# Transformer block: windowed attention, then top-two routing to eight experts

A Trainium2 kernel in raw Bass, and a series of changes to it. Each change is traced through the code, then its result is given.

The kernel takes eight sequences of 1024 tokens through layer norm, 16-head attention over a 64-wide window, a residual add, a second layer norm and a top-two router, then runs eight experts over the gathered slots. Each engine has its own function in the block and its own queue, and hand-counted semaphores order them. The vector engine adds the bias to each finished tile in `leave`, which fills the two-slot buffer `xbias`, and the sync engine stores one pair of tiles per `put_out`. Routed rows are staged in `send_rows`, except the last sequence's, which go straight from `rows_sb`, and scattered by gpsimd into `slots_dram`. After the last store and scatter, the expert loops load slots, compute, and add gated results into `out` with indirect DMAs.

## The inputs

The reference program's inputs, by name, type and shape:

~~~text
L0_attn_x: float32 [8, 1024, 128]
L0_attn_Wq: float32 [128, 128]
L0_attn_Wk: float32 [128, 128]
L0_attn_Wv: float32 [128, 128]
L0_attn_Wo: float32 [128, 128]
L0_ffn_w_router: float32 [128, 8]
L0_ffn_w1: float32 [8, 128, 512]
L0_ffn_w2: float32 [8, 512, 128]
L0_ffn_bias: float32 [1, 1, 128]
~~~

## The kernel

This version passes the check below. Parts that the changes do not touch are left out, as marked.

~~~python
import concourse.bass as bass
from concourse import mybir
from contextlib import ExitStack
F32 = mybir.dt.float32
F32R = mybir.dt.float32r
BF16 = mybir.dt.bfloat16
I32 = mybir.dt.int32
U32 = mybir.dt.uint32
ALU = mybir.AluOpType
ACT = mybir.ActivationFunctionType
AX = mybir.AxisListType
BATCH, SEQ, D = 8, 1024, 128
H, DH, WIN = 16, 8, 64
E, TOPK, F = 8, 2, 512
T = BATCH * SEQ
CAP = TOPK * T // E
P = 128
NTILE = T // P
TILES = SEQ // P
PAIRS = TILES // 2
NPAIR = NTILE // 2
BLK = WIN
HP = H // 2
QUADS = 4
HQ = H // QUADS
HALF = P // 2
UNIT = 2 * 512
STRIP = 32
ROW = D + E + 1
SPP = CAP // P
NEG = -1.0e30
EPS = 1e-5
MAGIC = float(0x5F3759DF)
LOWEST = -104.0
FC = F // P
START = 2
CHUNKS = SPP // 4
ADDED = 16 * 4 * CHUNKS // 2
LN_STEPS = 15
ROUTE_STEPS = 2 + 10 + 3 + 6
COUNTS_READ = 2 + 10 + 3 + 2
MASKS = 19
LATE = 25
def moe_block_kernel(nc, x, wq, wk, wv, wo, w_router, w1, w2, bias, out):
    ctx = ExitStack()
    with ctx:
        def sb(name, shape, dt=F32):
            return ctx.enter_context(nc.sbuf_tensor(name, shape, dt))
        def ps(name, shape):
            return ctx.enter_context(nc.psum_tensor(name, shape, F32))
        def sem(name):
            return ctx.enter_context(nc.semaphore(name))
        slots_dram = nc.dram_tensor("slots_dram", (E * CAP, ROW), F32, kind="Internal").ap()
# ... lines 54 to 114 left out
        with nc.sbuf_tensor("empty_rows", [P, SPP, ROW], F32) as empty_rows:
# ... lines 116 to 123 left out
        o_ps = ps("o_ps", [P, 512])
        proj_ps = ps("proj_ps", [P, 512])
        tail_ps = ps("tail_ps", [P, 512])
        ATT, LOGITS, COUNTS, MAXIMA = 128, 256, 256, 384
        hidden_ps = [sT_ps[:, i // 2, i % 2, :] for i in range(FC)]
        slotsT_ps = u_ps[:, :]
        y_ps = [o_ps, proj_ps]
        ld_qkv = sem("ld_qkv")
        ld_w = sem("ld_w")
        ld_x = [sem(f"ld_x{i}") for i in range(2)]
        c_pool = sem("c_pool")
        c_dve = sem("c_dve")
        d_ln = sem("d_ln")
        d_route = sem("d_route")
        d_rden = sem("d_rden")
        d_hi = sem("d_hi")
        d_hl = sem("d_hl")
        d_groups = sem("d_groups")
        d_init = sem("d_init")
        s_ln = sem("s_ln")
        s_xn = sem("s_xn")
        s_xnT = sem("s_xnT")
        s_xnT_sb = sem("s_xnT_sb")
        s_qk = sem("s_qk")
        s_k_sb = sem("s_k_sb")
# ... lines 149 to 196 left out
        block = ctx.enter_context(nc.Block())
        @block.sync
        def _(sp):
            xr = x.rearrange("b (s p) d -> p (b s) d", p=P)
            sp.dma_start(x_sb[:, 0:16, :], xr[:, 0:16, :]).then_inc(ld_x[0], 16)
            for src, dst in ((wq, wq_sb), (wk, wk_sb), (wv, wv_sb)):
                sp.dma_start(dst[:, :], src).then_inc(ld_qkv, 16)
            sp.dma_start(wr_sb[:, :], w_router).then_inc(ld_w, 16)
            sp.wait_ge(s_xn, 1)
            wo4 = wo.rearrange("(j two d) n -> two j d n", two=2, d=DH)
            for two in range(2):
                for j in range(HP):
                    sp.dma_start(wo_sb[(two * HP + j) * DH:(two * HP + j + 1) * DH, :], wo4[two, j]).then_inc(ld_w, 16)
            sp.dma_start(bias_sb[:, :], bias.rearrange("a b d -> (a b) d").to_broadcast([P, D])).then_inc(ld_w, 16)
            sp.dma_start(x_sb[:, 16:NTILE, :], xr[:, 16:NTILE, :]).then_inc(ld_x[1], 16)
            sp.wait_ge(c_pool, LATE)
            for e in range(E):
                sp.dma_start(slots_dram[e * CAP:(e + 1) * CAP, :].rearrange("(p j) w -> p (j w)", p=P),
                             empty_rows[:, :, :].rearrange("p j w -> p (j w)")).then_inc(d_init, 16)
            sp.dma_start(out[T:T + CAP, :].rearrange("(p j) w -> p j w", p=P),
                         empty_rows[:, :, 0:D]).then_inc(d_init, 16)
            out_tiles = out[0:T, :].rearrange("(t p) d -> p t d", p=P)
            def put_out(n):
                sp.wait_ge(s_xbias, 2 * n + 2)
                sp.dma_start(out_tiles[:, bass.ds(2 * n, 2), :],
                             xbias[:, bass.ds(n % 2, 1)].rearrange("p o s d -> p (o s) d")).then_inc(s_out, 16)
            def stage(g):
                sp.wait_ge(s_slot, g + 1)
                sp.dma_start(send_rows[:, :, :], rows_sb[:, :, :]).then_inc(s_send, 16)
            def load_weights(e, r):
                sp.dma_start(w1_sb[:, r:r + 1, :], w1_e[:, bass.ds(e, 1), :]).then_inc(ld_e[r], 16)
                sp.dma_start(w2_sb[:, r:r + 1, :, :], w2_e[:, bass.ds(e, 1)]).then_inc(ld_e[r], 16)
            w1_e = w1.rearrange("e h f -> h e f")
            w2_e = w2.rearrange("e (c p) h -> p e c h", p=P)
            def sequence(b, first=False):
                for p in range(PAIRS):
                    if not (first and p == 0):
                        put_out(b * PAIRS + p - 1)
                if not first:
                    stage(b - 1)
# ... lines 237 to 243 left out
            def load_slots(e, r):
                for c in range(CHUNKS):
                    sp.dma_start(xg[:, r:r + 1, 4 * c:4 * c + 4, :].rearrange("p o j w -> p o (j w)"),
                                 slots_e[:, bass.ds(e, 1), 4 * c * ROW:4 * (c + 1) * ROW]).then_inc(ld_g[r][c], 16)
            sp.wait_ge(s_out, 16 * NPAIR)
            sp.wait_ge(d_init, 16 * (E + 1))
            sp.wait_ge(s_scat, 16 * TOPK * NTILE)
            load_slots(0, 0)
            load_slots(1, 1)
            with sp.Fori(1, E // 2) as ee:
                for r in range(2):
                    sp.wait_ge(f_y, CHUNKS * (2 * ee - 1 + r))
                    sp.sem_inc(s_turn_sp, 1)
                    load_weights(2 * ee + r, r)
                    for i in range(2):
                        sp.wait_ge(f_add[i], ADDED * (2 * ee - 1 + r))
                        sp.sem_inc(s_turn_sp, 1)
                    load_slots(2 * ee + r, r)
        @block.gpsimd
        def _(pool):
            pool.memset(ident[:, :], 0.0).then_inc(c_pool, 1)
            pool.memset(headmask[:, :], float(DH) ** -0.5).then_inc(c_pool, 1)
            pool.memset(window[:, :, :], 0.0).then_inc(c_pool, 1)
            pool.memset(before[:, :], 1.0).then_inc(c_pool, 1)
# ... lines 268 to 270 left out
            pool.affine_select(out=headmask[:, :], in_=headmask[:, :], compare_op=ALU.is_ge, fill=0.0, base=0,
                               pattern=[[-DH, H]], channel_multiplier=1).then_inc(c_pool, 1)
            pool.wait_ge(c_pool, 6)
            pool.affine_select(out=headmask[:, :], in_=headmask[:, :], compare_op=ALU.is_ge, fill=0.0,
                               base=DH - 1, pattern=[[DH, H]], channel_multiplier=-1).then_inc(c_pool, 1)
            for half in range(2):
                rows = slice(half * BLK, half * BLK + BLK)
                pool.wait_ge(c_pool, 7 + 6 * half)
                for w in range(3):
                    if w == 0:
                        pool.memset(window[rows, w, 0:BLK], NEG).then_inc(c_pool, 1)
                    else:
                        pool.affine_select(out=window[rows, w, 0:BLK], in_=window[rows, w, 0:BLK],
# ... lines 284 to 289 left out
            def late_constants():
                pool.affine_select(out=before[:, :], in_=before[:, :], compare_op=ALU.is_gt, fill=0.0, base=0,
                                   pattern=[[1, P]], channel_multiplier=-1).then_inc(c_pool, 1)
                pool.memset(empty_rows[:, :, :], 0.0).then_inc(c_pool, 1)
                pool.iota(rows_sb[:, :, ROW - 1].bitcast(I32), pattern=[[P, TILES]], base=-SEQ,
                          channel_multiplier=1).then_inc(c_pool, 1)
                pool.iota(erank[:, :], pattern=[[-1, E]], base=E, channel_multiplier=0,
                          allow_small_or_imprecise_dtypes=True).then_inc(c_pool, 1)
                pool.iota(eslot[:, :], pattern=[[CAP, E]], base=0, channel_multiplier=0,
                          allow_small_or_imprecise_dtypes=True).then_inc(c_pool, 1)
                pool.wait_ge(c_pool, LATE - 1)
                pool.iota(empty_rows[:, :, ROW - 1].bitcast(I32), pattern=[[1, SPP]], base=T,
                          channel_multiplier=SPP).then_inc(c_pool, 1)
            def send(rows, tiles):
                for j in tiles:
                    for k in range(2):
                        pool.indirect_dma_start(
                            out=slots_dram,
                            out_offset=bass.IndirectOffsetOnAxis(ap=slot_id[:, k, j:j + 1].bitcast(U32), axis=0),
                            in_=rows[:, j, :],
                            in_offset=None, bounds_check=E * CAP - 1, oob_is_err=False).then_inc(s_scat, 16)
            def sends(b, t):
                if t == 1:
                    pool.wait_ge(s_send, START + 16 * (b - 1))
                    pool.sem_inc(s_turn_pool, 1)
                if 1 <= t < 5:
                    send(send_rows, range(2 * t - 2, 2 * t))
                if t == 6:
                    pool.wait_ge(s_scat, 16 * TOPK * TILES * (b - 1))
                    pool.sem_inc(s_sent, 1)
            late_constants()
            pool.wait_ge(d_init, 16 * (E + 1))
            for b in range(2, BATCH):
                for t in range(TILES):
                    sends(b, t)
            pool.wait_ge(s_send, START + 16 * (BATCH - 1))
            pool.sem_inc(s_turn_pool, 1)
            send(send_rows, range(TILES))
            pool.wait_ge(s_scat, 16 * TOPK * TILES * (BATCH - 1))
            pool.sem_inc(s_sent, 1)
            pool.wait_ge(s_slot, BATCH)
            pool.sem_inc(s_turn_pool, 1)
            send(rows_sb, range(TILES))
            def add_results(ee, r):
                for c in range(CHUNKS):
                    pool.wait_ge(f_y_sb, 2 + (2 * ee + r) * CHUNKS + c + 1)
                    pool.sem_inc(s_turn_pool, 1)
                    pool.wait_ge(d_init, 16 * (E + 1))
                    for k in range(4):
                        pool.indirect_dma_start(
# ... lines 340 to 343 left out
                            in_offset=None, bounds_check=T + CAP - 1, oob_is_err=True,
                            compute_op=ALU.add).then_inc(f_add[c % 2], 16)
                pool.wait_ge(f_add[0], ADDED * (2 * ee + r + 1))
                pool.sem_inc(s_turn_pool, 1)
                pool.wait_ge(f_add[1], ADDED * (2 * ee + r + 1))
                pool.sem_inc(f_added, 1)
            pool.wait_ge(s_out, 16 * NPAIR)
            with pool.Fori(0, E // 2) as ee:
                for r in range(2):
                    add_results(ee, r)
        @block.scalar
        def _(act):
            def normed(n):
                b, p = n // PAIRS, n % PAIRS
                act.wait_ge(s_ln, 1 if b == 0 else max(b, 2))
                if n >= 2:
                    act.wait_ge(s_xnT, n - 1)
                for s in range(2):
                    last = nc.scalar.activation(xn[:, p % 2, s, :], x_sb[:, 2 * n + s, :], ACT.Identity,
# ... lines 363 to 365 left out
            def normed_again(b, h):
                act.wait_ge(s_ln, b + 2)
                act.wait_ge(s_send, START + 16 * (b - 1))
                for t in range(4 * h, 4 * h + 4):
                    last = nc.scalar.activation(rows_sb[:, t, 0:D], x_sb[:, (b - 1) * TILES + t, :], ACT.Identity,
                                                bias=ln2[:, t:t + 1], scale=rs_y[:, t:t + 1])
                last.then_inc(s_xn2, 1)
            def normed_T(n, p):
                act.wait_ge(s_xnT, n + 1)
                nc.scalar.copy(xnT[:, BLK + p * 2 * P:BLK + (p + 1) * 2 * P], proj_ps[:, 0:2 * P]).then_inc(s_xnT_sb, 1)
            def query_key(n, p):
                act.wait_ge(s_qk, n + 1)
                if n >= 2:
                    act.wait_ge(s_fill, 4 * n - 4)
                for h in range(HQ):
                    nc.scalar.activation(qbd[:, p % 2, :, :, h, :].rearrange("p s b q -> p (s b) q"),
                                         proj_ps[:, 0:2 * P].rearrange("p (c q) -> p c q", q=BLK), ACT.Copy,
                                         scale=quadmask[:, h:h + 1])
                nc.scalar.copy(kT[:, BLK + p * 2 * P:BLK + (p + 1) * 2 * P],
                               proj_ps[:, 2 * P:4 * P]).then_inc(s_k_sb, 1)
            def values(n, p):
                act.wait_ge(s_v, n + 1)
                def put(out_rows, rows, ring, first, count, tile):
                    out_v = v_sb[out_rows, ring, first:first + 2 * count - 1:2, :, 0:2 * DH]
                    in_v = proj_ps[rows, tile * P:(tile + count) * P].rearrange("p (t j c) -> p t j c", t=count, c=2 * DH)
                    return nc.scalar.activation(out_v, in_v, ACT.Copy)
# ... lines 392 to 394 left out
                put(low, high, p, 2, 1, 0)
                put(low, high, (p + 1) % PAIRS, 0, 1, 1).then_inc(s_v_sb, 1)
            def exps(g, gp):
                act.wait_ge(s_scoresT, 2 * g + gp + 1)
                nc.scalar.activation(probsT[:, gp].rearrange("p b k h q -> p (b k h q)"),
                                     sT_ps[:, gp].rearrange("p b c -> p (b c)"), ACT.Exp).then_inc(s_exp, 1)
            def weighted_out(g):
                act.wait_ge(s_pv, 2 * g + 2)
                nc.scalar.copy(u_sb[:, :, :].rearrange("p i q -> p (i q)"), u_ps[:, :]).then_inc(s_u, 1)
            def context_T(g):
                act.wait_ge(s_ctxT, g + 1)
                nc.scalar.copy(ctxT[:, :], tail_ps[:, 0:P]).then_inc(s_ctxT_sb, 1)
            def normed_again_T(b, h, bank=o_ps):
                act.wait_ge(s_xn2T, 2 * (b - 1) + h + 1)
                nc.scalar.copy(xn2T[:, h, :], bank[:, :]).then_inc(s_xn2T_sb, 1)
            def gate_exps(g):
                act.wait_ge(s_shift, g + 1)
                nc.scalar.activation(r_ex[:, :, :], r_sh[:, :, :], ACT.Exp).then_inc(s_rexp, 1)
            def slot(b, t, first=False, last=False):
                g = b * TILES + t
                if t == 5 and not first:
                    normed_again_T(b, 0)
                exps(g, 0)
                if t == 7 and not first:
                    gate_exps(b - 1)
                if not (first and t == 0):
                    weighted_out(g - 1)
                if t % 2 == 0 and (t < 4 or not last):
                    normed_T(b * PAIRS + (t + 4) // 2, (t + 4) // 2 % PAIRS)
                if t % 2 == 1 and (t < 5 or not last):
                    query_key(b * PAIRS + (t + 3) // 2, (t + 3) // 2 % PAIRS)
                if t == 4 and not first:
                    normed_again(b, 0)
                if t == 5 and not first:
                    normed_again_T(b, 1)
                exps(g, 1)
                if t == 4 and not first:
                    normed_again(b, 1)
                if t % 2 == 1 and (t < 7 or not last):
                    values(b * PAIRS + (t + 1) // 2, (t + 1) // 2 % PAIRS)
                if t == 0 or t in (4, 6) and not last:
                    normed(b * PAIRS + (t + 6) // 2)
                if t == 3 and not last:
                    normed(b * PAIRS + 4)
                if not (first and t == 0):
                    context_T(g - 1)
            normed(0)
            normed(1)
            normed_T(0, 0)
            act.wait_ge(c_dve, 1)
            query_key(0, 0)
            act.wait_ge(c_dve, 2)
            values(0, 0)
            normed_T(1, 1)
            query_key(1, 1)
            normed(2)
            for t in range(TILES):
                slot(0, t, first=True)
            for b in range(1, BATCH - 1):
                for t in range(TILES):
                    slot(b, t)
            for t in range(TILES):
                slot(BATCH - 1, t, last=True)
            weighted_out(NTILE - 1)
            context_T(NTILE - 1)
            normed_again_T(BATCH, 0, proj_ps)
            normed_again_T(BATCH, 1)
            gate_exps(BATCH - 1)
            def slots_hi(q, c):
                act.wait_ge(f_xT, q + 1)
                nc.scalar.activation(xT_hl[:, c % 2, 0, :], slotsT_ps, ACT.Copy).then_inc(f_xT_hi, 1)
            def experts(ee, last=False):
                for c in range(2 * CHUNKS):
                    q = ee * 2 * CHUNKS + c
                    for f in range(FC):
                        act.wait_ge(f_h, q * FC + f + 1)
                        nc.scalar.activation(hT[:, c % 2, f, :], hidden_ps[f], ACT.Gelu_apprx_tanh).then_inc(f_gelu, 1)
                    if not (last and c == 2 * CHUNKS - 1):
                        slots_hi(q + 1, c + 1)
# ... lines 474 to 478 left out
        def _(dve):
            class Chain:
                def __init__(self, done, base):
                    self.done, self.base, self.steps = done, base, 0
                def mark(self, instruction):
                    instruction.then_inc(self.done, 1)
                    self.steps += 1
                def wait(self):
                    dve.wait_ge(self.done, self.base + self.steps)
            def tile_stats(at, tile):
                return nc.vector.bn_stats(stats[:, at, :], x_sb[:, bass.ds(tile, 1), :].rearrange("p o d -> p (o d)"))
            def norms(chain, lo, hi, steps):
                m, v, y, a, d = mean[:, lo:hi], veps[:, lo:hi], rs_y[:, lo:hi], rs_a[:, lo:hi], diff[:, lo:hi]
                for step in steps:
                    chain.wait()
                    if step == 1:
                        nc.vector.tensor_tensor(out=m, in0=stats[:, lo:hi, 1], in1=stats[:, lo:hi, 4], op=ALU.add)
                        nc.vector.tensor_tensor(out=v, in0=stats[:, lo:hi, 2], in1=stats[:, lo:hi, 5], op=ALU.add)
                        chain.mark(nc.vector.tensor_tensor(out=d, in0=stats[:, lo:hi, 1], in1=stats[:, lo:hi, 4],
                                                           op=ALU.subtract))
                    elif step == 2:
                        nc.vector.tensor_scalar(m, m, 0.5, None, ALU.mult)
                        nc.vector.tensor_scalar(v, v, 1.0 / D, EPS, ALU.mult, ALU.add)
                        chain.mark(nc.vector.scalar_tensor_tensor(out=d, in0=d, scalar=0.25, in1=d,
                                                                  op0=ALU.mult, op1=ALU.mult))
                    elif step == 3:
                        chain.mark(nc.vector.tensor_tensor(out=v, in0=v, in1=d, op=ALU.add))
                    elif step == 4:
                        chain.mark(nc.vector.tensor_scalar(rs_i[:, lo:hi], v.bitcast(I32), 1, None,
                                                           ALU.logical_shift_right))
                    elif step == 5:
                        chain.mark(nc.vector.tensor_scalar(y.bitcast(I32), rs_i[:, lo:hi], -1.0, MAGIC, ALU.mult, ALU.add))
                    elif step % 3 == 0:
                        chain.mark(nc.vector.scalar_tensor_tensor(out=a, in0=y, scalar=-0.5, in1=y,
                                                                  op0=ALU.mult, op1=ALU.mult))
                    elif step % 3 == 1:
                        chain.mark(nc.vector.tensor_tensor(out=a, in0=a, in1=v, op=ALU.mult))
                    else:
                        chain.mark(nc.vector.scalar_tensor_tensor(out=y, in0=a, scalar=1.5, in1=y,
                                                                  op0=ALU.add, op1=ALU.mult))
            def keep_norms(chain, lo, seq):
                chain.wait()
                nc.vector.scalar_tensor_tensor(out=ln1[:, seq % 2, 0, :], in0=mean[:, lo:lo + TILES], scalar=-1.0,
                                               in1=rs_y[:, lo:lo + TILES], op0=ALU.mult, op1=ALU.mult)
                return nc.vector.tensor_copy(ln1[:, seq % 2, 1, :], rs_y[:, lo:lo + TILES])
            def part_max(u):
                dve.wait_ge(s_fill, u + 1)
                nc.vector.tensor_reduce(kmax[:, u % 2, :], sT_ps[:, u % 2].rearrange("p b (c q) -> p (b c) q", q=32),
                                        AX.X, ALU.max, apply_transpose=True).then_inc(s_kmax, 1)
            def shifts(u):
                dve.wait_ge(s_maxT, u + 1)
                nc.vector.tensor_reduce(negmax[:, :], tail_ps[:, MAXIMA:MAXIMA + P].rearrange("p (k q) -> p q k", q=32),
                                        AX.X, ALU.max, negate=True).then_inc(s_negmax, 1)
                dve.wait_ge(s_negmax, u + 1)
                nc.vector.tensor_copy(negmax_hi[:, :], negmax[:, :]).then_inc(d_hi, 1)
                dve.wait_ge(d_hi, u + 1)
                nc.vector.scalar_tensor_tensor(out=negmax_hl[:, :], in0=negmax_hi[:, :], scalar=lowrow[:, 0:1],
                                               in1=negmax[:, :], op0=ALU.mult, op1=ALU.add).then_inc(d_hl, 1)
                dve.wait_ge(d_hl, u + 1)
                nc.vector.tensor_tensor(out=moving[:, u % 2, :, :],
# ... lines 539 to 541 left out
            def normalise(g):
                dve.wait_ge(s_uT, g + 1)
                o = o_ps[:, :].rearrange("p (j c) -> p j c", c=STRIP)
                nc.vector.reciprocal(rden[:, :], o[:, :, 2 * DH]).then_inc(d_rden, 1)
                dve.wait_ge(d_rden, g + 1)
                for par in range(2):
                    q = slice(par * BLK, (par + 1) * BLK)
                    last = nc.vector.tensor_tensor(out=ctx_sb[q, :, par, :].rearrange("p b (j d) -> p b j d", d=DH),
                                                   in0=o[q, :, par * DH:(par + 1) * DH].rearrange("p (b j) d -> p b j d", b=2),
                                                   in1=rden[q, :].rearrange("p (b j) -> p b j", b=2).unsqueeze(3).to_broadcast([BLK, 2, HP, DH]),
                                                   op=ALU.mult)
                last.then_inc(s_ctx, 1)
            def residual(g):
                dve.wait_ge(s_att, g + 1)
                t = x_sb[:, bass.ds(g, 1), :].rearrange("p o d -> p (o d)")
                nc.vector.tensor_tensor(out=t, in0=tail_ps[:, ATT:ATT + D], in1=t, op=ALU.add).then_inc(s_x2, 1)
            def leave(g):
                n = g // 2
                if g % 2 == 0 and n >= 1:
                    dve.wait_ge(s_out, 16 * n)
                nc.vector.tensor_tensor(out=xbias[:, n % 2, g % 2, :], in0=x_sb[:, g, :], in1=bias_sb[:, :],
                                        op=ALU.add).then_inc(s_xbias, 1)
            def logits(b):
                dve.wait_ge(s_lg, b)
                nc.vector.tensor_copy(logits_sb[:, :, :].rearrange("p t e -> p (t e)"),
                                      tail_ps[:, LOGITS:LOGITS + TILES * E]).then_inc(s_lg_sb, 1)
            def pick(chain, k, part):
                rank = erank[:, :].unsqueeze(1).to_broadcast([P, TILES, E])
                over_e = r_m[:, :].unsqueeze(2).to_broadcast([P, TILES, E])
                chain.wait()
                if part == "others":
                    chain.mark(nc.vector.scalar_tensor_tensor(out=r_pos[:, :, :], in0=r_oh[:, 0, :, :], scalar=-1.0e9,
                                                              in1=r_sh[:, :, :], op0=ALU.mult, op1=ALU.add))
                elif part == "largest":
# ... lines 576 to 588 left out
            def shift(chain, g, part):
# ... lines 590 to 597 left out
                else:
                    chain.wait()
                    nc.vector.tensor_scalar(r_sh[:, :, :], r_sh[:, :, :], LOWEST, None, ALU.max).then_inc(s_shift, 1)
                    dve.wait_ge(s_shift, g + 1)
            def gates(chain, g, part):
                if part == 0:
                    chain.wait()
                    nc.vector.tensor_tensor(out=r_sel[:, 0:TILES, :], in0=r_oh[:, 0, :, :], in1=r_oh[:, 1, :, :],
                                            op=ALU.add).then_inc(s_sel, 1)
                elif part == 1:
                    ids = rows_sb[:, :, ROW - 1].bitcast(I32)
                    dve.wait_ge(s_send, START + 16 * g)
                    nc.vector.tensor_scalar(ids, ids, float(SEQ), None, ALU.add)
                    dve.wait_ge(s_rexp, g + 1)
# ... lines 612 to 620 left out
            def positions(chain, g, part):
                if part == 0:
                    dve.wait_ge(s_pos, g + 1)
                    pos = tail_ps[:, COUNTS:COUNTS + (TILES + 1) * E].rearrange("p (t e) -> p t e", e=E)
                    chain.mark(nc.vector.tensor_tensor(out=r_pos[:, :, :], in0=pos[:, 0:TILES, :],
                                                       in1=r_cnt[:, :].unsqueeze(1).to_broadcast([P, TILES, E]),
                                                       op=ALU.add))
                    chain.wait()
                    chain.mark(nc.vector.tensor_tensor(out=r_cnt[:, :], in0=pos[:, TILES, :], in1=r_cnt[:, :],
                                                       op=ALU.add))
                    return
                chain.wait()
                if part == 1:
                    chain.mark(nc.vector.tensor_scalar(r_t[:, :, :], r_pos[:, :, :], float(CAP), float(1 << 20),
                                                       ALU.is_ge, ALU.mult))
                elif part == 2:
                    chain.mark(nc.vector.tensor_tensor(out=r_pos[:, :, :], in0=r_pos[:, :, :], in1=r_t[:, :, :], op=ALU.add))
                elif part == 3:
                    chain.mark(nc.vector.tensor_tensor(out=r_pos[:, :, :], in0=r_pos[:, :, :],
                                                       in1=eslot[:, :].unsqueeze(1).to_broadcast([P, TILES, E]), op=ALU.add))
                elif part == 4:
                    for k in range(2):
                        last = nc.vector.tensor_tensor(out=r_oh[:, k, :, :], in0=r_oh[:, k, :, :], in1=r_pos[:, :, :],
                                                       op=ALU.mult)
                    chain.mark(last)
                else:
                    dve.wait_ge(s_sent, START + g)
                    for k in range(2):
                        last = nc.vector.tensor_reduce(slot_id[:, k, :], r_oh[:, k, :, :], AX.X, ALU.max)
                    last.then_inc(s_slot, 1)
            nc.vector.memset(kT[:, 0:BLK], 0.0)
            nc.vector.memset(xnT[:, 0:BLK], 0.0)
            for i, free in enumerate((s_send, s_sent, f_added)):
                nc.vector.memset(scratch[:, i:i + 1], 0.0).then_inc(free, START)
            nc.vector.memset(scratch[:, 15:16], 0.0).then_inc(f_y_sb, 2)
            dve.wait_ge(ld_x[0], 16)
# ... lines 657 to 660 left out
            norms(chain, 0, TILES, range(1, LN_STEPS))
            keep_norms(chain, 0, 0).then_inc(s_ln, 1)
            dve.wait_ge(c_pool, 7)
            nc.vector.tensor_reduce(quadmask[:, :], headmask[:, :].rearrange("p (g h) -> p h g", g=QUADS),
                                    AX.X, ALU.add)
            nc.vector.tensor_tensor(out=onehot[:, :], in0=ident[:, 0:BLK], in1=ident[:, BLK:P],
                                    op=ALU.add).then_inc(c_dve, 1)
            for b in range(2):
                half = slice(b * HALF, (b + 1) * HALF)
# ... lines 670 to 679 left out
            nc.vector.memset(r_sel[:, TILES, :], 0.0)
            nc.vector.memset(v_sb[0:BLK, 0, 0, :, 0:2 * DH], 0.0)
            nc.vector.memset(r_cnt[:, :], 0.0).then_inc(c_dve, 1)
            part_max(0)
            shifts(0)
            def gap(b, t, half, chain, first):
                g = b * TILES + t
                if half == 1 and not (first and t < 2):
                    dve.wait_ge(s_x2, g - 1)
                    done = tile_stats((t - 2) % TILES, g - 2)
                    if t == 1:
                        chain.mark(done)
                    leave(g - 2)
                if first and t < 2:
                    if t == 1 and half == 0:
                        dve.wait_ge(ld_x[1], 16)
                        dve.wait_ge(ld_w, 16 * 18)
                    for i in range(4 * half, 4 * half + 4):
                        done = tile_stats(t * TILES + i, (1 + t) * TILES + i)
                    if t == 1 and half == 1:
                        chain.mark(done)
                elif t < 2 and half == 0 and b + 2 < BATCH:
                    tile_stats(TILES + 6 + t, (b + 2) * TILES + 6 + t)
                elif t >= 2 and half == 1 and b + 3 < BATCH:
                    tile_stats(TILES + t - 2, (b + 3) * TILES + t - 2)
            def fill(b, t, half, chain, route, old_route, first=False):
                ahead = b + 2 < BATCH
                hi = 2 * TILES if ahead else TILES
                if (t, half) == (2, 0):
                    if not first:
                        dve.wait_ge(s_xn2, 2 * (b - 1))
                    norms(chain, 0, hi, range(1, 4))
                if (t, half) == (2, 1):
                    norms(chain, 0, hi, range(4, 9))
                if (t, half) == (3, 0):
# ... lines 715 to 718 left out
                    if ahead:
                        dve.wait_ge(s_xn, b * PAIRS + PAIRS)
                        done = keep_norms(chain, TILES, b)
                    if not first:
                        chain.wait()
                        done = nc.vector.scalar_tensor_tensor(out=ln2[:, :], in0=mean[:, 0:TILES], scalar=-1.0,
                                                              in1=rs_y[:, 0:TILES], op0=ALU.mult, op1=ALU.mult)
                    done.then_inc(s_ln, 1)
                if first:
                    return
# ... lines 729 to 746 left out
                if b > 1 and (t, half) == (0, 1):
                    for part in range(4, 6):
                        positions(old_route, b - 2, part)
            def slot(b, t, chain, route, old_route, first=False, last=False):
                g = b * TILES + t
                ahead = t + 1 < TILES or not last
                part_max(2 * g + 1)
                gap(b, t, 0, chain, first)
                if not (first and t < 2):
                    residual(g - 2)
                if not first and t == 6:
                    logits(b)
                if b > 1 and t == 0:
                    positions(old_route, b - 2, 0)
                shifts(2 * g + 1)
                fill(b, t, 0, chain, route, old_route, first)
                if ahead:
                    part_max(2 * g + 2)
                gap(b, t, 1, chain, first)
                if not (first and t == 0):
                    normalise(g - 1)
                if ahead:
                    shifts(2 * g + 2)
                fill(b, t, 1, chain, route, old_route, first)
            def sequence(b, old_route, first=False, last=False):
                chain = Chain(d_ln, LN_STEPS * (b + 1))
                route = Chain(d_route, ROUTE_STEPS * (b - 1))
                for t in range(TILES):
                    slot(b, t, chain, route, old_route, first, last)
                assert chain.steps == LN_STEPS
                assert old_route is None or old_route.steps == ROUTE_STEPS
                return None if first else route
            old_route = None
            for b in range(BATCH):
                old_route = sequence(b, old_route, first=(b == 0), last=(b == BATCH - 1))
            chain = Chain(d_ln, LN_STEPS * (BATCH + 1))
            route = Chain(d_route, ROUTE_STEPS * (BATCH - 1))
            residual(NTILE - 2)
            normalise(NTILE - 1)
            dve.wait_ge(s_x2, NTILE - 1)
            tile_stats(TILES - 2, NTILE - 2)
            residual(NTILE - 1)
            leave(NTILE - 2)
            for part in range(6):
                positions(old_route, BATCH - 2, part)
            dve.wait_ge(s_x2, NTILE)
            chain.mark(tile_stats(TILES - 1, NTILE - 1))
            leave(NTILE - 1)
            dve.wait_ge(s_xn2, 2 * (BATCH - 1))
            norms(chain, 0, TILES, range(1, LN_STEPS))
            chain.wait()
            dve.wait_ge(s_send, START + 16 * (BATCH - 1))
            for t in range(TILES):
                last = nc.vector.tensor_scalar(rows_sb[:, t, 0:D], x_sb[:, NTILE - TILES + t, :], mean[:, t:t + 1],
                                               rs_y[:, t:t + 1], ALU.subtract, ALU.mult)
                if t % 4 == 3:
                    last.then_inc(s_xn2, 1)
            logits(BATCH)
            dve.wait_ge(s_lg_sb, BATCH)
            for part in range(3):
# ... lines 807 to 822 left out
            def slots_lo(q, c):
                dve.wait_ge(f_xT_hi, q + 1)
                nc.vector.tensor_tensor(out=xT_hl[:, c % 2, 1, :], in0=slotsT_ps, in1=xT_hl[:, c % 2, 0, :],
                                        op=ALU.subtract).then_inc(f_xT_lo, 1)
            def gated(ee, q, c):
                r = c // CHUNKS
                dve.wait_ge(f_y, q + 1)
                if c < 2:
                    dve.wait_ge(f_added, START + 2 * ee)
                else:
                    dve.wait_ge(f_add[c % 2], 16 * 4 * (ee * CHUNKS + c // 2))
                gate = xg[:, r, (c % CHUNKS) * 4:(c % CHUNKS) * 4 + 4, bass.ds(D + 2 * ee + r, 1)]
                nc.vector.tensor_tensor(out=y_sb[:, c % 2, :, :],
                                        in0=y_ps[c % 2][:, :].rearrange("p (k d) -> p k d", k=4),
                                        in1=gate.to_broadcast([P, 4, D]), op=ALU.mult).then_inc(f_y_sb, 1)
            def experts(ee, last=False, first=False):
                for c in range(2 * CHUNKS):
                    q = ee * 2 * CHUNKS + c
# ... lines 841 to 859 left out
        def _(pe):
            mm = nc.tensor.matmul
            def normed_T(n, p):
                pe.wait_ge(s_xn, n + 1)
                for s in range(2):
                    last = nc.tensor.transpose(proj_ps[:, s * P:(s + 1) * P], xn[:, p % 2, s, :], ident[:, :])
                last.then_inc(s_xnT, 1)
            def query_key(n, p):
                pe.wait_ge(s_xnT_sb, n + 1)
                pair = xnT[:, BLK + p * 2 * P:BLK + (p + 1) * 2 * P]
                mm(proj_ps[:, 0:2 * P], wq_sb[:, :], pair, start=True, stop=True)
                mm(proj_ps[:, 2 * P:4 * P], wk_sb[:, :], pair, start=True, stop=True).then_inc(s_qk, 1)
            def values(n, p):
                for s in range(2):
                    at = BLK + (2 * p + s) * P
                    last = mm(proj_ps[:, s * P:(s + 1) * P], xnT[:, at:at + P], wv_sb[:, :], start=True, stop=True)
                last.then_inc(s_v, 1)
# ... lines 877 to 895 left out
            def maxima_T(u):
                pe.wait_ge(s_kmax, u + 1)
                for i in range(4):
                    last = mm(tail_ps[STRIP * i:STRIP * (i + 1), MAXIMA:MAXIMA + P], kmax[:, u % 2, :], ident[:, :],
                              start=True, stop=True)
                last.then_inc(s_maxT, 1)
            def shifted(u):
                pe.wait_ge(s_moving, u + 1)
                for b in range(2):
                    rows = slice(b * HALF, (b + 1) * HALF)
                    last = mm(sT_ps[:, u % 2, b, :], ones[rows, :], moving[rows, u % 2, :, :].rearrange("p c q -> p (c q)"),
                              start=False, stop=True, skip_group_check=True)
                last.then_inc(s_scoresT, 1)
            def weighted(t, gp):
                for blk in range(2):
# ... lines 911 to 917 left out
            def weighted_T(g):
                pe.wait_ge(s_u, g + 1)
                for i in range(4):
                    last = nc.tensor.transpose(o_ps[:, i * P:(i + 1) * P], u_sb[:, i, :], ident[:, :])
                last.then_inc(s_uT, 1)
            def context_T(g):
                pe.wait_ge(s_ctx, g + 1)
                for blk in range(2):
                    last = mm(tail_ps[:, blk * BLK:(blk + 1) * BLK], ctx_sb[:, blk, :, :].rearrange("p h c -> p (h c)"),
                              fold[:, :], start=True, stop=True)
                last.then_inc(s_ctxT, 1)
            def project(g):
                last = mm(tail_ps[:, ATT:ATT + D], ctxT[:, :], wo_sb[:, :], start=True, stop=True)
                last.then_inc(s_att, 1)
            def normed_again_T(b, h, bank=o_ps):
                pe.wait_ge(s_xn2, 2 * (b - 1) + h + 1)
                for i in range(4):
                    last = nc.tensor.transpose(bank[:, i * P:(i + 1) * P], rows_sb[:, 4 * h + i, 0:D],
                                               ident[:, :])
                last.then_inc(s_xn2T, 1)
            def router(b, tiles):
                pe.wait_ge(s_xn2T_sb, 2 * (b - 1) + 1 + max(tiles) // 4)
                for i in tiles:
                    last = mm(tail_ps[:, LOGITS + i * E:LOGITS + (i + 1) * E], xn2T[:, i // 4, (i % 4) * P:(i % 4 + 1) * P],
                              wr_sb[:, :], start=True, stop=True)
                return last
            def counts(g):
                pe.wait_ge(s_sel, g + 1)
                sel = r_sel[:, :, :].rearrange("p t e -> p (t e)")
                W = (TILES + 1) * E
# ... lines 948 to 951 left out
                return last
            def slot(b, t, first=False, last=False):
                g = b * TILES + t
                ahead = t + 1 < TILES or not last
# ... lines 956 to 974 left out
                if left:
                    pe.wait_ge(s_x2, g - 1)
                    if t == 6 and not first:
                        pe.wait_ge(s_lg_sb, b)
# ... lines 979 to 1058 left out
            PARTS = ((0, 0), (0, 1), (1, 0))
            def slots_T(ee, c):
                pe.wait_ge(ld_g[c // CHUNKS][c % CHUNKS], 16 * ee + 16)
                for k in range(4):
                    last = nc.tensor.transpose(slotsT_ps[:, k * P:(k + 1) * P],
                                               xg[:, c // CHUNKS, (c % CHUNKS) * 4 + k, 0:D], ident[:, :])
                last.then_inc(f_xT, 1)
# ... lines 1066 to 1108 left out
_INS = ["L0_attn_x", "L0_attn_Wq", "L0_attn_Wk", "L0_attn_Wv", "L0_attn_Wo", "L0_ffn_w_router",
        "L0_ffn_w1", "L0_ffn_w2", "L0_ffn_bias"]
def kernel(**inputs):
# ... lines 1112 to 1117 left out
    for name in _INS:
        a = _np.ascontiguousarray(inputs[name])
        arrays[f"in_{name}"] = a
        args.append(nc.dram_tensor(f"in_{name}", a.shape, _mybir.dt.from_np(a.dtype), kind="ExternalInput").ap())
    out = nc.dram_tensor("out_0", (T + CAP, D), _mybir.dt.float32, kind="ExternalOutput").ap()
# ... lines 1123 to 1126 left out
~~~

## The check

Each version is built for the chip and then run in the instruction-level simulator with its race detector on. The run must end, and the outputs must be finite and agree with the reference within bounds. A version can fail by a data race (a PSUM bank conflict among them), a semaphore race, a deadlock, NaN or inf, wrong values, a read of memory that it has not written, or a refusal by the build. The simulator fills memory that was never written with NaN and refuses most reads of bytes that still belong to an earlier tile.

## Change 1, to the kernel above

This one passes the check and is taken as given; a later change starts from it.

~~~diff
--- before.py
+++ after.py
@@ -308,6 +308,14 @@
                             out_offset=bass.IndirectOffsetOnAxis(ap=slot_id[:, k, j:j + 1].bitcast(U32), axis=0),
                             in_=rows[:, j, :],
                             in_offset=None, bounds_check=E * CAP - 1, oob_is_err=False).then_inc(s_scat, 16)
+            def leave(n, early=False):
+                pool.wait_ge(s_x2, 2 * n + 2)
+                if not early:
+                    pool.wait_ge(s_out, 16 * n)
+                pool.tensor_tensor(out=xbias[:, bass.ds(n % 2, 1)].rearrange("p o s d -> p (o s) d"),
+                                   in0=x_sb[:, bass.ds(2 * n, 2), :],
+                                   in1=bias_sb[:, :].unsqueeze(1).to_broadcast([P, 2, D]),
+                                   op=ALU.add).then_inc(s_xbias, 1)
             def sends(b, t):
                 if t == 1:
                     pool.wait_ge(s_send, START + 16 * (b - 1))
~~~

## Change 2, to the kernel above

~~~diff
--- before.py
+++ after.py
@@ -404,9 +404,21 @@
             def context_T(g):
                 act.wait_ge(s_ctxT, g + 1)
                 nc.scalar.copy(ctxT[:, :], tail_ps[:, 0:P]).then_inc(s_ctxT_sb, 1)
-            def normed_again_T(b, h, bank=o_ps):
+            def normed_again_T(b, h):
                 act.wait_ge(s_xn2T, 2 * (b - 1) + h + 1)
-                nc.scalar.copy(xn2T[:, h, :], bank[:, :]).then_inc(s_xn2T_sb, 1)
+                nc.scalar.copy(xn2T[:, h, :], o_ps[:, :]).then_inc(s_xn2T_sb, 1)
+            def normed_last():
+                act.wait_ge(s_ln, BATCH + 2)
+                act.wait_ge(s_send, START + 16 * (BATCH - 1))
+                for t in range(6):
+                    last = nc.scalar.activation(rows_sb[:, t, 0:D], x_sb[:, (BATCH - 1) * TILES + t, :], ACT.Identity,
+                                                bias=ln2[:, t:t + 1], scale=rs_y[:, t:t + 1])
+                    if t in (3, 5):
+                        last.then_inc(s_xn2, 1)
+            def normed_last_T(part, tiles, bank):
+                act.wait_ge(s_xn2T, 2 * (BATCH - 1) + part + 1)
+                cols = slice(tiles[0] % 4 * P, (tiles[-1] % 4 + 1) * P)
+                nc.scalar.copy(xn2T[:, tiles[0] // 4, cols], bank[:, cols]).then_inc(s_xn2T_sb, 1)
             def gate_exps(g):
                 act.wait_ge(s_shift, g + 1)
                 nc.scalar.activation(r_ex[:, :, :], r_sh[:, :, :], ACT.Exp).then_inc(s_rexp, 1)
@@ -457,8 +469,10 @@
                 slot(BATCH - 1, t, last=True)
             weighted_out(NTILE - 1)
             context_T(NTILE - 1)
-            normed_again_T(BATCH, 0, proj_ps)
-            normed_again_T(BATCH, 1)
+            normed_last()
+            normed_last_T(0, range(0, 4), proj_ps)
+            normed_last_T(1, range(4, 6), o_ps)
+            normed_last_T(2, range(6, 8), u_ps)
             gate_exps(BATCH - 1)
             def slots_hi(q, c):
                 act.wait_ge(f_xT, q + 1)
~~~

The change has the scalar engine normalise six tiles of the last sequence in `normed_last` and copy the transposed rows in three parts from `proj_ps`, `o_ps` and `u_ps`. Two things are to be checked: whether the vector engine raises `s_ln` to `BATCH + 2` with `ln2` written for that sequence, and whether the tensor engine's increments of `s_xn2T` and transposed tiles match the three parts.

The vector engine raises `s_ln` once with `keep_norms(chain, 0, 0).then_inc(s_ln, 1)` and once per sequence with `done.then_inc(s_ln, 1)` in `fill`: 1 + 8 = 9. The write of `ln2` stands in that same step of `fill`. After the eighth sequence the vector engine writes `rows_sb` itself from `mean` and `rs_y`, then enters `logits(BATCH)`, which waits for `s_lg` at 8. `normed_last` waits for `BATCH + 2`, which is 10.

The tensor engine's `normed_again_T` transposes four tiles per increment of `s_xn2T`. For b = 8, h = 0 and 1 carry the counts 15 and 16, while part 2 of `normed_last_T` waits for 17. This second fault is met later, because the `s_ln` wait is the first line of `normed_last`.

The scalar engine therefore parks with `s_ln` at 9 of 10. `s_xn2T_sb` stays at 14, two for each of b = 1 to 7, and `router` for b = 8 needs 15 or more. The logits are not produced, the vector engine stays in `logits(BATCH)`, and nothing behind it can raise `s_ln`.

Verdict: it deadlocks.

Result: the version deadlocked.

~~~text
DeadlockException: Deadlock detected!
simulate(): machine quiescent with 41 timeline(s) still parked — deadlock:
  core 0 I-10194: parked on DeviceAcquire { device: Engine { engine: PE, component: WAIT_STAGE }, role: OTHER, parts: DeviceParts { mask: 65535, mode: 0 } }
  core 0 I-10194: parked on SemWait { wait: SyncWait { sync_type: semaphore, id: 140, ant_name: Some("s_xn2T_sb"), wait_mode: sem_ge_imm, wait_value: Some(16), wait_reg: None }, receive_overhead_ns: 29 }
  core 0 I-10195: parked on DeviceAcquire { device: Engine { engine: PE, component: WAIT_STAGE }, role: OTHER, parts: DeviceParts { mask: 65535, mode: 0 } }
  core 0 I-10196: parked on DeviceAcquire { device: Engine { engine: PE, component: WAIT_STAGE }, role: OTHER, parts: DeviceParts { mask: 65535, mode: 0 } }
[cut]
~~~

## Change 3, to the kernel above

~~~diff
--- before.py
+++ after.py
@@ -133,6 +133,7 @@
         ld_x = [sem(f"ld_x{i}") for i in range(2)]
         c_pool = sem("c_pool")
         c_dve = sem("c_dve")
+        c_zeros = sem("c_zeros")
         d_ln = sem("d_ln")
         d_route = sem("d_route")
         d_rden = sem("d_rden")
@@ -206,7 +207,8 @@
             wo4 = wo.rearrange("(j two d) n -> two j d n", two=2, d=DH)
             for two in range(2):
                 for j in range(HP):
-                    sp.dma_start(wo_sb[(two * HP + j) * DH:(two * HP + j + 1) * DH, :], wo4[two, j]).then_inc(ld_w, 16)
+                    at = two * HP + 4 * (j // 2 % 2) + 2 * (j // 4) + j % 2
+                    sp.dma_start(wo_sb[at * DH:(at + 1) * DH, :], wo4[two, j]).then_inc(ld_w, 16)
             sp.dma_start(bias_sb[:, :], bias.rearrange("a b d -> (a b) d").to_broadcast([P, D])).then_inc(ld_w, 16)
             sp.dma_start(x_sb[:, 16:NTILE, :], xr[:, 16:NTILE, :]).then_inc(ld_x[1], 16)
             sp.wait_ge(c_pool, LATE)
@@ -217,7 +219,7 @@
                          empty_rows[:, :, 0:D]).then_inc(d_init, 16)
             out_tiles = out[0:T, :].rearrange("(t p) d -> p t d", p=P)
             def put_out(n):
-                sp.wait_ge(s_xbias, 2 * n + 2)
+                sp.wait_ge(s_xbias, n + 1)
                 sp.dma_start(out_tiles[:, bass.ds(2 * n, 2), :],
                              xbias[:, bass.ds(n % 2, 1)].rearrange("p o s d -> p (o s) d")).then_inc(s_out, 16)
             def stage(g):
~~~

The change declares a semaphore `c_zeros`, loads the row groups of `wo_sb` in another order, and has `put_out` wait for `s_xbias` at `n + 1`. Two things are to be checked: whether `s_xbias` at `n + 1` means that both tiles of `xbias[:, n % 2]` are written, and whether the row order of `wo_sb` matches the row order of `ctxT` in `project`.

`leave(g)` writes one tile, `xbias[:, n % 2, g % 2, :]`, and adds 1 to `s_xbias`, so a pair adds 2. `put_out(0)` now waits for 1, which `leave(0)` alone supplies. Its DMA reads `xbias[:, bass.ds(n % 2, 1)]`, both tiles of slot 0. `leave(0)` is called from `gap` at t = 2 and `leave(1)` at t = 3, with a slot of vector work between them. The sync engine is released while `xbias[:, 0, 1, :]` has never been written, and the store reads those bytes. On a chip the store would carry whatever lay there into `out`.

`normalise` lays `ctx_sb` out by parity, then j, then d, and `context_T` turns those columns into the rows of `ctxT`. The printed `(two * HP + j)` follows that order. The new `at` sends j = 0 to 7 to 0, 1, 4, 5, 2, 3, 6, 7, so in `project` the rows of j = 2 to 5 meet other heads' weights. This second fault shows only when outputs are compared; the store of pair 0 reads unwritten memory during the first sequence.

Verdict: it reads memory that it has not written, or goes out of bounds.

Result: the version read memory that it had not written, or went out of bounds.

~~~text
RuntimeError: Attempt to read data for sbuf tensor xbias (id: 51) accessed memory that's partially uninitialized
~~~

## Change 4, to the kernel above

~~~diff
--- before.py
+++ after.py
@@ -693,7 +693,6 @@
                 if first and t < 2:
                     if t == 1 and half == 0:
                         dve.wait_ge(ld_x[1], 16)
-                        dve.wait_ge(ld_w, 16 * 18)
                     for i in range(4 * half, 4 * half + 4):
                         done = tile_stats(t * TILES + i, (1 + t) * TILES + i)
                     if t == 1 and half == 1:
@@ -786,7 +785,6 @@
             dve.wait_ge(s_x2, NTILE - 1)
             tile_stats(TILES - 2, NTILE - 2)
             residual(NTILE - 1)
-            leave(NTILE - 2)
             for part in range(6):
                 positions(old_route, BATCH - 2, part)
             dve.wait_ge(s_x2, NTILE)
~~~

The change removes the vector engine's wait for `ld_w` at `16 * 18` and the call `leave(NTILE - 2)` after the last sequence. Two things are to be checked: whether `s_xbias` still reaches the count of the last `put_out` with every tile of `xbias` written, and whether `bias_sb` is known to have landed before the first `leave` reads it.

Each `leave` adds 1 to `s_xbias`. `gap` calls `leave(g - 2)` once per slot for g = 2 to 63, which covers tiles 0 to 61 and gives 62. After the loop only `leave(NTILE - 1)` remains, so the total is 63. `sp.wait_ge(s_out, 16 * NPAIR)` needs 32 stores, and the store of pair 31 waits for `2 * 31 + 2` = 64. Tile 62 is never written either: `xbias[:, 1, 0, :]` still holds tile 58 from pair 29.

`ld_w` counts 18 DMAs: one for `wr_sb`, 16 for `wo_sb`, one for `bias_sb`. The removed wait named their full total. `leave(0)` still stands behind `dve.wait_ge(s_x2, g - 1)` with g = 2, so behind `residual(0)` and `s_att` from `project`, which reads `wo_sb`; a wait of the tensor engine for `ld_w` is not among the printed lines, so they leave this place open. No count of `s_xbias` depends on it.

The sync engine parks in `put_out(31)` at 63 of 64. `s_out` then stops at 496 of 512, so gpsimd waits ahead of `add_results`. `load_slots` is never issued, `slots_T` waits on `ld_g`, and the scalar engine waits on `f_xT`.

Verdict: it deadlocks.

Result: the version deadlocked.

~~~text
DeadlockException: Deadlock detected!
simulate(): machine quiescent with 17 timeline(s) still parked — deadlock:
  The program has branches, so an instruction said to be still to come may never run.
  Core 0: SP is stuck at I-167 (DMACopy, kernel.py:221): s_xbias (Sem136) is 63 and must be >= 64. Everything found on this core that adds to it has run; DVE I-5157 (TensorTensor, kernel.py:562) is the last in program order.
  Core 0: ACT is stuck at I-2121 (Activation, kernel.py:465): f_xT (Sem166) is 0 and must be >= 1. PE I-10207 (Matmult, kernel.py:1061) would add 1, but comes 3 i
~~~

## Change 5, to the kernel above

~~~diff
--- before.py
+++ after.py
@@ -557,8 +557,8 @@
                 nc.vector.tensor_tensor(out=t, in0=tail_ps[:, ATT:ATT + D], in1=t, op=ALU.add).then_inc(s_x2, 1)
             def leave(g):
                 n = g // 2
-                if g % 2 == 0 and n >= 1:
-                    dve.wait_ge(s_out, 16 * n)
+                if g % 2 == 0 and n >= 2:
+                    dve.wait_ge(s_out, 16 * (n - 1))
                 nc.vector.tensor_tensor(out=xbias[:, n % 2, g % 2, :], in0=x_sb[:, g, :], in1=bias_sb[:, :],
                                         op=ALU.add).then_inc(s_xbias, 1)
             def logits(b):
~~~

The change makes `leave` wait for `s_out` at `16 * (n - 1)` from the third pair on, where it waited for `16 * n` from the second. Two things are to be checked: whether that count proves the store of pair `n - 2` complete while the store of pair `n - 1` may be in flight, and whether `xbias[:, n % 2]` has no other reader when `leave` writes it.

`put_out(n)` waits only for `s_xbias` at `2 * n + 2`; it does not wait for an earlier store. When `leave(4)` opens pair n = 2, `leave(0)` to `leave(3)` have raised `s_xbias` to 4, so stores 0 and 1 may both be in flight. Both add to `s_out`. The new wait is for 16 out of a possible 32. The Trainium skill's page on DMA says a transfer over 128 partitions runs on 16 engines, each adding 1 when its own share lands, and that two transfers sharing a semaphore can fill each other's count. Twelve increments from store 0 and four from store 1 make 16 while store 0 still has four shares to finish. The wait can be met by either store, which is a semaphore race.

`xbias[:, n % 2]` was last read by store n - 2, and store n - 1 reads the other slot, so two slots are the right distance. Pairs 0 and 1 write fresh slots and need no wait. What is missing is proof that store n - 2 ended: `leave(4)` can overwrite `xbias[:, 0, 0, :]` while store 0 still reads it, on a chip as well.

Verdict: it fails with a semaphore race.

Result: the version failed with a semaphore race.

~~~text
SemaphoreRace: DVE (I-2709) waits for semaphore $137 s_out >= 16, which can be met by SP (I-87) (incremented it to 16) and also by SP (I-89) (incremented it to 32): on hardware the wait may pass after either.
~~~

## Change 6, on top of change 1

~~~diff
--- before.py
+++ after.py
@@ -300,14 +300,16 @@
                 pool.wait_ge(c_pool, LATE - 1)
                 pool.iota(empty_rows[:, :, ROW - 1].bitcast(I32), pattern=[[1, SPP]], base=T,
                           channel_multiplier=SPP).then_inc(c_pool, 1)
+            def send_tile(rows, j, k):
+                pool.indirect_dma_start(
+                    out=slots_dram,
+                    out_offset=bass.IndirectOffsetOnAxis(ap=slot_id[:, k, j:j + 1].bitcast(U32), axis=0),
+                    in_=rows[:, j, :],
+                    in_offset=None, bounds_check=E * CAP - 1, oob_is_err=False).then_inc(s_scat, 16)
             def send(rows, tiles):
                 for j in tiles:
                     for k in range(2):
-                        pool.indirect_dma_start(
-                            out=slots_dram,
-                            out_offset=bass.IndirectOffsetOnAxis(ap=slot_id[:, k, j:j + 1].bitcast(U32), axis=0),
-                            in_=rows[:, j, :],
-                            in_offset=None, bounds_check=E * CAP - 1, oob_is_err=False).then_inc(s_scat, 16)
+                        send_tile(rows, j, k)
             def leave(n, early=False):
                 pool.wait_ge(s_x2, 2 * n + 2)
                 if not early:
@@ -316,20 +318,41 @@
                                    in0=x_sb[:, bass.ds(2 * n, 2), :],
                                    in1=bias_sb[:, :].unsqueeze(1).to_broadcast([P, 2, D]),
                                    op=ALU.add).then_inc(s_xbias, 1)
-            def sends(b, t):
-                if t == 1:
+            turns = [(t, half) for t in range(1, TILES) for half in range(2)][1:]
+            turns = sorted(turns + [(3, 0), (5, 0), (7, 0)])
+            def sends(b, t, half):
+                if (t, half) == turns[0]:
                     pool.wait_ge(s_send, START + 16 * (b - 1))
                     pool.sem_inc(s_turn_pool, 1)
-                if 1 <= t < 5:
-                    send(send_rows, range(2 * t - 2, 2 * t))
-                if t == 6:
-                    pool.wait_ge(s_scat, 16 * TOPK * TILES * (b - 1))
-                    pool.sem_inc(s_sent, 1)
+                for n, turn in enumerate(turns):
+                    if turn == (t, half):
+                        send_tile(send_rows, n // 2, n % 2)
+            def sent(b):
+                pool.wait_ge(s_scat, 16 * TOPK * TILES * (b - 1))
+                pool.sem_inc(s_sent, 1)
+            def slot(b, t, first=False, second=False):
+                if t == 0 and b > 2:
+                    sent(b - 1)
+                for half in range(2):
+                    pool.wait_ge(s_scoresT, 2 * (b * TILES + t) + half + 1)
+                    if not (first or second):
+                        sends(b, t, half)
+                    if t % 2 == 1 and half == 1 and not (first and t == 1):
+                        leave(b * PAIRS + (t - 3) // 2, early=first and t < 5)
             late_constants()
+            pool.wait_ge(ld_w, 16 * 18)
+            for t in range(TILES):
+                slot(0, t, first=True)
             pool.wait_ge(d_init, 16 * (E + 1))
-            for b in range(2, BATCH):
+            for t in range(TILES):
+                slot(1, t, second=True)
+            for b in range(2, BATCH - 1):
                 for t in range(TILES):
-                    sends(b, t)
+                    slot(b, t)
+            for t in range(TILES):
+                slot(BATCH - 1, t)
+            sent(BATCH - 1)
+            leave(NPAIR - 1)
             pool.wait_ge(s_send, START + 16 * (BATCH - 1))
             pool.sem_inc(s_turn_pool, 1)
             send(send_rows, range(TILES))
@@ -563,12 +586,6 @@
                 dve.wait_ge(s_att, g + 1)
                 t = x_sb[:, bass.ds(g, 1), :].rearrange("p o d -> p (o d)")
                 nc.vector.tensor_tensor(out=t, in0=tail_ps[:, ATT:ATT + D], in1=t, op=ALU.add).then_inc(s_x2, 1)
-            def leave(g):
-                n = g // 2
-                if g % 2 == 0 and n >= 1:
-                    dve.wait_ge(s_out, 16 * n)
-                nc.vector.tensor_tensor(out=xbias[:, n % 2, g % 2, :], in0=x_sb[:, g, :], in1=bias_sb[:, :],
-                                        op=ALU.add).then_inc(s_xbias, 1)
             def logits(b):
                 dve.wait_ge(s_lg, b)
                 nc.vector.tensor_copy(logits_sb[:, :, :].rearrange("p t e -> p (t e)"),
@@ -697,11 +714,9 @@
                     done = tile_stats((t - 2) % TILES, g - 2)
                     if t == 1:
                         chain.mark(done)
-                    leave(g - 2)
                 if first and t < 2:
                     if t == 1 and half == 0:
                         dve.wait_ge(ld_x[1], 16)
-                        dve.wait_ge(ld_w, 16 * 18)
                     for i in range(4 * half, 4 * half + 4):
                         done = tile_stats(t * TILES + i, (1 + t) * TILES + i)
                     if t == 1 and half == 1:
@@ -794,12 +809,10 @@
             dve.wait_ge(s_x2, NTILE - 1)
             tile_stats(TILES - 2, NTILE - 2)
             residual(NTILE - 1)
-            leave(NTILE - 2)
             for part in range(6):
                 positions(old_route, BATCH - 2, part)
             dve.wait_ge(s_x2, NTILE)
             chain.mark(tile_stats(TILES - 1, NTILE - 1))
-            leave(NTILE - 1)
             dve.wait_ge(s_xn2, 2 * (BATCH - 1))
             norms(chain, 0, TILES, range(1, LN_STEPS))
             chain.wait()
~~~

The change moves `leave` from the vector engine to gpsimd, one call per pair, and spreads the scatters over half-slots paced by `s_scoresT`. Two things are to be checked: whether the increments of `s_xbias` reach the count for which each `put_out` waits, and whether `s_sent` is incremented after the scatters that read `slot_id` and in time for `positions` to proceed.

The gpsimd `leave(n)` writes both tiles of a pair in one instruction and adds 1 to `s_xbias`. `slot` calls it for n = 0, 1, 2 in sequence 0 and four times in each later sequence, and `leave(NPAIR - 1)` follows: 32 increments in all. `put_out(n)` still waits for `2 * n + 2`, which was built for two increments per pair; the last store would need 64.

`turns` holds 13 half-slots plus three repeats, 16 scatters for eight tiles times two. Their `s_send` wait follows `stage`, which itself waits for `s_slot`. `sent(2)` at the head of `slot(3, 0)` waits for `s_scat` at 256 and raises `s_sent` to 3, the count that `positions` for g = 1 needs. This place holds.

The first place closes a circle in sequence 0. `leave(0)` at t = 3 is early and raises `s_xbias` to 1. `put_out(0)` waits for 2. The next increment is `leave(1)` at t = 5, not early, which first waits for `s_out` at 16. Only `put_out(0)` can supply that, so sync and gpsimd wait on each other.

Verdict: it deadlocks.

Result: the version deadlocked.

~~~text
DeadlockException: Deadlock detected!
simulate(): machine quiescent with 43 timeline(s) still parked — deadlock:
  core 0 I-1521: parked on SemWait { wait: SyncWait { sync_type: semaphore, id: 148, ant_name: Some("s_send"), wait_mode: sem_ge_imm, wait_value: Some(18), wait_reg: None }, receive_overhead_ns: 8 }
  core 0 I-1522: parked on DeviceAcquire { device: Engine { engine: Activation, component: WAIT_STAGE }, role: OTHER, parts: DeviceParts { mask: 65535, mode: 0 } }
  core 0 I-1523: parked on DeviceAcquire { device: Engine { engine: Activation, component: WAIT_STAGE }, role: OTHER, parts: DeviceParts { mask: 65535, mode: 0 } }
  core 0 I-1524: parked on DeviceAcquire { device: Engine { engine: Activation, component: WAIT_STAGE }, role: OTHER, parts: DeviceParts { mask: 65535, mode: 0 } }
[cut]
~~~
